# A change to a kernel

A Trainium2 kernel in Tile. Each change is traced through the code before it is run; then its result is given, and at the end why.

## The inputs

From the reference program:

~~~python
kernel_name = 'mk_decoder_postln_d1_seqx_r4_360cb6'
~~~

The reference program's inputs, by name, type and shape:

~~~text
x: float32 [16, 256, 512]
ctx_2048: float32 [16, 256, 512]
mask_Bx1x2048_fk1: float32 [16, 1, 512]
L0_attn_W_in_states: float32 [1024, 512]
L0_attn_W_in_gates: float32 [1024, 512]
L0_attn_conv_w: float32 [1024, 4]
L0_attn_conv_b: float32 [1024]
L0_attn_W_dt: float32 [128, 1024]
L0_attn_W_b: float32 [16, 1024]
L0_attn_W_c: float32 [16, 1024]
L0_attn_W_dtproj: float32 [1024, 128]
L0_attn_b_dtproj: float32 [1024]
L0_attn_A_log: float32 [1024, 16]
L0_attn_D: float32 [1024]
L0_attn_W_out: float32 [512, 1024]
L0_xattn_Wq: float32 [256, 256]
L0_xattn_bq: float32 [256]
L0_xattn_Wk: float32 [256, 256]
L0_xattn_bk: float32 [256]
L0_xattn_Wv: float32 [256, 256]
L0_xattn_bv: float32 [256]
L0_ffn_w_gate_up: float32 [4096, 512]
L0_ffn_w_down: float32 [512, 2048]
~~~

## The kernel

This version passes the check below. Parts that the changes do not touch are left out, as marked.

~~~python
# ... lines 1 to 3 stand in the diff
from concourse import mybir
from concourse.masks import make_identity
from concourse._compat import with_exitstack
F32 = mybir.dt.float32
F32R = mybir.dt.float32r
BF16 = mybir.dt.bfloat16
FP8 = mybir.dt.float8e4
AF = mybir.ActivationFunctionType
ALU = mybir.AluOpType
AX = mybir.AxisListType
PSUM = bass.MemoryType.PSUM
DRAM = bass.MemoryType.DRAM
P = 128
L = 256
H = 512
DI = 1024
NS = 16
NDT = DI // P
NH = 16
HD = 16
F = 2048
G = 2
NEG = 1000000.0
DSC = 0.25
MAGIC = 12582912.0
LN_EPS = 1e-5
Q_EPS = 1e-5
# ... lines 31 to 47 stand in the diff
    nc = tc.nc
    NB = x.shape[0]
    cp = ctx.enter_context(tc.tile_pool(name="const", bufs=1))
    mp = ctx.enter_context(tc.tile_pool(name="mamba", bufs=1))
    ap_ = ctx.enter_context(tc.tile_pool(name="attn", bufs=1))
    ps = ctx.enter_context(tc.tile_pool(name="ps", bufs=1, space=PSUM))
    dr = ctx.enter_context(tc.tile_pool(name="dram", bufs=1, space=DRAM))
    uid = [0]
    def nm(s):
        uid[0] += 1
        return f"{s}_{uid[0]}"
    def after(later, earlier, sync=False):
        k = mybir.DependencyClass.Sync if sync else mybir.DependencyClass.NoSync
        tc.add_manual_dep(later.ins, earlier.ins.name, mybir.DependencyInfo(k, mybir.DependencyReason.DATA), reason="order")
    def const(shape, dt, s):
        return cp.tile(shape, dt, tag=s, name=s)
    def mt(tag, shape, bufs, dt=F32):
        return mp.tile(shape, dt, tag=tag, name=nm(tag), bufs=bufs)
    def at(tag, shape, bufs, dt=F32):
        return ap_.tile(shape, dt, tag=tag, name=nm(tag), bufs=bufs)
    def qk(shape, dt=F32):
# ... lines 69 to 78 stand in the diff
        t, n = BANK[k]
        return ps.tile(shape, F32, tag=t, name=nm(t), bufs=n)
    ident = const([P, P], F32, "ident")
    make_identity(nc, ident)
    dv = const([P, NDT, 23], F32, "dv")
    nc.sync.dma_start(out=dv, in_=dvec)
    cw = const([P, NDT, 5], F32, "cw")
    nc.vector.tensor_scalar(cw, dv[:, :, 0:5], 0.5, None, ALU.mult)
    mhalf = const([P, 2], F32, "mhalf")
    nc.vector.memset(mhalf, -0.5)
    nmag = const([P, 1], F32, "nmag")
# ... lines 90 to 96 stand in the diff
    nc.scalar.activation(al, al, AF.Exp)
    A = const([P, NDT, NB4, NS // NB4], F32, "A")
    for n in range(NB4):
        r = slice(n * DB, (n + 1) * DB)
        src = al[r].rearrange("p t g (n j) -> p (t g) n j", n=NB4)[:, :, n, :]
        nc.vector.tensor_scalar(A[r].rearrange("p t g j -> p (t g) j"), src, -1.0, None, ALU.mult)
    sel = const([P, DB], F32, "sel")
    nc.vector.tensor_reduce(sel, ident.rearrange("p (n d) -> p d n", n=NB4), AX.X, ALU.add)
    dA_t = []
    for i in range(2):
        t = ps.tile([P, 2, L], F32, tag=f"dA{i}", name=f"dA{i}", bufs=1)
        nc.vector.memset(t[:, :, 0:1], 0.0)
        dA_t.append(t)
    dA_i = [0]
    av_t = ps.tile([P, 2, L], F32, tag="av", name="av", bufs=1)
    avl = [None]
    vaug_f = const([P, 4, NH * VW + 16], F32, "vaug")
    nc.gpsimd.memset(vaug_f, 1.0)
    vaug = vaug_f[:, :, : NH * VW].rearrange("p s (h v) -> p s h v", v=VW)
    sq_t = [dr.tile([NH, KROWS, H], F32, tag=f"sq{i}", name=f"sq{i}") for i in range(2)]
# ... lines 117 to 127 stand in the diff
        nc.sync.dma_start(out=msk, in_=mask.rearrange("b o t -> (b o) t"))
        g = qf([NB, H])
        nc.vector.tensor_scalar(g, msk, -1.0, NEG / DSC, ALU.add, ALU.mult)
        for src, rq, rk in ((msk, (0, 1, 2), None), (g, (3, 4, 5), (0, 2, 1))):
            hi = qk([NB, H], F32R)
            nc.scalar.copy(hi, src)
            lo = qk([NB, H], F32R)
            nc.vector.tensor_tensor(lo, src, hi.bitcast(F32), ALU.subtract)
            for r, t in zip(rq, (hi, hi, lo)):
                nc.sync.dma_start(out=mrow_q[r], in_=t.bitcast(F32))
            if rk is not None:
                for r, t in zip(rk, (hi, hi, lo)):
                    nc.sync.dma_start(out=mrow_k[r], in_=t.bitcast(F32))
        o = qk([KROWS, H])
        nc.vector.memset(o, 1.0)
        z = qk([KROWS, H])
# ... lines 144 to 146 left out
        for i in range(2):
            for t_, f_ in ((sq_t[i], z), (sk_t[i], o)):
                for r0, r1 in ((0, 2), (RM + 6, KROWS)):
                    n = r1 - r0
                    nc.sync.dma_start(
                        out=t_[:, r0:r1, :].rearrange("h r t -> r h t"),
                        in_=f_[r0:r1, None, :].broadcast_to([n, NH, H]),
                    )
    gu_q = dr.tile([8, P, 4 * 512], FP8, tag="gu_q", name="gu_q")
    dn_q = dr.tile([4, P, 4 * 512], FP8, tag="dn_q", name="dn_q")
    wsc = const([P, 2], F32, "wsc")
    wiv = const([P, 2], F32, "wiv")
    wst = const([P, 24], F32, "wst")
# ... lines 160 to 166 stand in the diff
        def stat(j):
            w = w_load(j)
            nc.vector.tensor_reduce(wst[:, j : j + 1], w, AX.XY, ALU.add, apply_absolute_value=True)
        def total():
            s2 = at("ws2", [P, 2], 1)
# ... lines 172 to 178 stand in the diff
            nc.vector.tensor_scalar(wsc[:, 1:2], pt[:, 1:2], 1.0 / (F * H), Q_EPS, ALU.mult, ALU.max)
            nc.vector.reciprocal(wiv, wsc)
        def quant(j):
            w = w_load(j)
            c, r = divmod(j, 2)
# ... lines 184 to 190 stand in the diff
        th = [lambda j=j: stat(j) for j in range(24)]
        th.append(total)
        th += [lambda j=j: quant(j) for j in range(24)]
        return th
    def layernorm(r, o):
        st = at("lst", [P, 2, 6], 2)
        mv = at("lmv", [P, 2, 2], 2)
        for i in range(2):
            nc.vector.bn_stats(st[:, i, :], r[:, i, :])
            nc.vector.bn_aggr(mv[:, i, :], st[:, i, :])
        rs = at("lrs", [P, 2], 2)
        nc.gpsimd.tensor_scalar(rs, mv[:, :, 1], LN_EPS, None, ALU.add)
        nc.gpsimd.tensor_tensor(rs, rs, mhalf, ALU.pow)
        nb = at("lnb", [P, 2], 2)
        nc.gpsimd.tensor_tensor(nb, mv[:, :, 0], rs, ALU.mult)
        nc.gpsimd.tensor_scalar(nb, nb, -1.0, None, ALU.mult)
        for i in range(2):
            nc.scalar.activation(o[:, i, :], r[:, i, :], AF.Identity, bias=nb[:, i : i + 1], scale=rs[:, i : i + 1])
    S = [{} for _ in range(NB)]
    def xload(b):
# ... lines 211 to 232 stand in the diff
                for j in (2, 1, 0):
                    s = 3 - j
                    nc.vector.scalar_tensor_tensor(
                        z[:, i, s:], hs[:, i, : L - s], cw[:, d, j : j + 1], z[:, i, s:], ALU.mult, ALU.add
                    )
            if d0 % 4 == 0:
                st["u"][d0 // 4] = mt("u", [P, 4, L], UB)
# ... lines 240 to 322 stand in the diff
            if len(done) < NB4:
                return
            red = mm_ps([P, 512], "E")
            for j in range(NS // NB4):
                for g, (h, _) in enumerate(done):
                    m = nc.tensor.matmul(
                        red[DB * g : DB * g + DB, :L], sel, h[:, j, :], start=j == 0, stop=j == NS // NB4 - 1, tile_position=(0, DB * g)
                    )
                    if j == 0 and g < NB4 - 1:
                        after(m, done[-1][1], True)
            done.clear()
# ... lines 334 to 350 stand in the diff
            if len(pend) > LAG:
# ... lines 352 to 364 stand in the diff
                c = at("ctx", [P, H], 2)
                nc.sync.dma_start(out=c, in_=ctx_in[b, k * P : (k + 1) * P, :])
                st["ctx"].append(c)
            mb = at("mb", [P, H], 1)
            nc.sync.dma_start(out=mb, in_=mask[b].broadcast_to([P, H]))
            st["mb"] = mb
            ms = at("ms", [P, 4], 2)
            nc.sync.dma_start(out=ms, in_=mask[b, 0].rearrange("(k p) -> p k", p=P))
            st["ms"] = ms
            mr = at("mr", [P, 64], 1)
            nc.sync.dma_start(out=mr, in_=mask[b, 0].rearrange("(a e) -> a e", a=8)[None].broadcast_to([16, 8, 64]))
            st["mr"] = mr
            st["so"] = dr.tile([NH, 32, H], F32, tag="so", name=nm("so"), bufs=2)
            st["sr"] = dr.tile([NH, H], F32, tag="sr", name=nm("sr"), bufs=2)
            for dst, src in (("sq", mrow_q), ("sk", mrow_k)):
                nc.sync.dma_start(
                    out=st[dst][:, RM : RM + 6, :],
                    in_=src[:, b, :][None].broadcast_to([NH, 6, H]),
                )
        def split_store(m, p, bcol, dst, slots_hi, slots_lo):
            nc.vector.scalar_tensor_tensor(p, p, bqk_t[:, m, bcol : bcol + 1], st["mb"], ALU.add, ALU.mult)
            hi = qf([P, H], F32R)
# ... lines 387 to 422 stand in the diff
            u = st["u"][d0 // 4][:, d0 % 4 : d0 % 4 + 2, :]
            nc.vector.scalar_tensor_tensor(u, u, 0.5, g, ALU.mult, ALU.mult)
        def outproj_load():
# ... lines 426 to 445 stand in the diff
            for t_, src in ((QS, "sq"), (KS, "sk")):
                nc.sync.dma_start(out=t_, in_=st[src][2 * g : 2 * g + 2].rearrange("h r t -> (h r) t"))
            st[("QS", g)] = (QS, KS)
            st[("mx", g)] = at("mx", [P, G, 4], 3)
        def score(lhs, rhs, j, c):
            rows = slice(KROWS * j, KROWS * (j + 1))
            p = mm_ps([P, 512], "S")
            nc.tensor.matmul(
                p, lhs[rows, c * P : (c + 1) * P].bitcast(F32R), rhs[rows, :].bitcast(F32R), start=True, stop=True
            )
            return p
        def maxima(g):
            QS, KS = st[("QS", g)]
# ... lines 459 to 473 stand in the diff
            for j in range(G):
                if i < NH // G:
                    QS, KS = st[("QS", i)]
                    p = score(QS, KS, j, c)
                    nc.vector.tensor_reduce(st[("mx", i)][:, j, c : c + 1], p, AX.X, ALU.max)
            for j in range(G):
                if g >= 0:
                    QS, KS = st[("QS", g)]
                    p = score(KS, QS, j, c)
                    e = at("pT", [P, G, H], PTB) if j == 0 else e
                    x = nc.scalar.activation(e[:, j, :], p, AF.Exp, scale=DSC)
            if g >= 0:
# ... lines 486 to 488 left out
                for t in range(2):
                    for j in range(G):
                        k = 2 * t + j
                        c0 = (G * g + j) * VW
                        m = nc.tensor.matmul(
                            av[32 * k : 32 * k + 32, :],
                            vaug_f[:, c, c0 : c0 + 32],
                            e[:, j, t * L : (t + 1) * L],
                            start=c == 0,
                            stop=c == 3,
                            tile_position=(0, 32 * k),
                        )
                        if j < G - 1:
                            after(m, x, True)
                        if c == 0 and k == 0 and avl[0] is not None:
                            after(m, avl[0])
                        if c == 0 and k > 0:
                            after(m, first)
                        if k == 0:
# ... lines 508 to 555 stand in the diff
            nc.vector.tensor_reduce(ax, x2, AX.X, ALU.max, apply_absolute_value=True)
            nc.gpsimd.tensor_scalar(ax, ax, Q_EPS, None, ALU.max)
            rx = at("frx", [P, 2], 1)
            nc.vector.reciprocal(rx, ax)
            nc.gpsimd.tensor_scalar(rx, rx, 127.0, None, ALU.mult)
            cc = at("fcc", [P, 2], 2)
            nc.gpsimd.tensor_scalar(cc, ax, wsc[:, 0:1], 1.0 / 127.0, ALU.mult, ALU.mult)
            hc = at("fhc", [P, 2], 2)
            nc.gpsimd.tensor_scalar(hc, cc, 0.5, None, ALU.mult)
# ... lines 565 to 571 stand in the diff
            for k in range(4):
                p = mm_ps([P, 512], "F")
                for t in range(2):
# ... lines 575 to 593 stand in the diff
            for k in range(4):
                nc.tensor.matmul(pb, st["xqT"][:, k, t * P : (t + 1) * P], wb[:, k, :], start=k == 0, stop=k == 3)
            nc.vector.tensor_tensor(hb, hb, pb, ALU.mult)
# ... lines 597 to 603 stand in the diff
            nc.vector.tensor_scalar(am, am, c2, Q_EPS, ALU.mult, ALU.max)
            sh = at("fsh", [P, 1], 1)
            nc.vector.reciprocal(sh, am)
# ... lines 607 to 652 stand in the diff
        k, m = w.shape
        return np.ascontiguousarray(w.reshape(k // P, P, m).transpose(1, 0, 2))
    x = v["x"]
    win = np.concatenate([v["L0_attn_W_in_states"], v["L0_attn_W_in_gates"]], 0)
    wbc = np.concatenate([v["L0_attn_W_b"], v["L0_attn_W_c"]], 0)
    dvec = np.concatenate(
        [
            v["L0_attn_conv_w"],
            v["L0_attn_conv_b"][:, None],
# ... lines 662 to 667 left out
    wqkv = np.concatenate([v["L0_xattn_Wq"], v["L0_xattn_Wk"], v["L0_xattn_Wv"]], 0)
    bqk = np.stack([v["L0_xattn_bq"].reshape(2, P).T, v["L0_xattn_bk"].reshape(2, P).T], 2)
    return [
        ("x", x),
        ("xT", x.transpose(0, 2, 1)),
        ("ctx", v["ctx_2048"]),
        ("mask", v["mask_Bx1x2048_fk1"]),
        ("winT", tile_k(win.T)),
        ("wdtT", tile_k(v["L0_attn_W_dt"].T)),
        ("wbcT", tile_k(wbc.T)),
        ("wdpT", v["L0_attn_W_dtproj"].T),
        ("woutT", tile_k(v["L0_attn_W_out"].T)),
        ("dvec", tile_k(dvec)),
        ("wqkvT", tile_k(wqkv.T)),
        ("bqk", bqk),
        ("bv", v["L0_xattn_bv"][None, :]),
        ("wguT", tile_k(v["L0_ffn_w_gate_up"].T)),
        ("wdnT", tile_k(v["L0_ffn_w_down"].T)),
    ]
def _build(v):
    import numpy as np
    import concourse.bacc as bacc
    nc = bacc.Bacc("TRN2", target_bir_lowering=False, num_devices=1)
    arrays, args = {}, []
    for name, a in _layout(v):
        a = np.ascontiguousarray(a)
        arrays[f"in_{name}"] = a
        args.append(nc.dram_tensor(f"in_{name}", a.shape, mybir.dt.from_np(a.dtype), kind="ExternalInput").ap())
    args.append(nc.dram_tensor("out_0", v["x"].shape, F32, kind="ExternalOutput").ap())
# ... lines 697 to 699 left out
def kernel(**inputs):
    import numpy as np
    from concourse.bass_utils import run_bass_kernel_spmd
    v = {k: np.asarray(a) for k, a in inputs.items()}
# ... lines 704 to 706 left out
~~~

## The check

Each version is built for the chip and then run in the instruction-level simulator with its race detector on. The run must end, and the outputs must be finite and agree with the reference within bounds. A version can fail by a data race, a semaphore race, a deadlock, NaN or inf, wrong values, a read of memory that it has not written, or a refusal by the build. The simulator fills memory that was never written with NaN and refuses most reads of bytes that still belong to an earlier tile. Tile gives a tile its slot at its first write; tiles of one tag take their slots in the order in which the code first writes them, while other ready work may be reordered; a deadlock over slots is found when the kernel is built. The race detector takes semaphore waits and drains, with what follows from them, as order. Queue order serves between TensorE's matmuls and transposes, except in the row-tile case below; on another engine it does not order a compute instruction's write after an earlier compute instruction's read, whatever the distance. It also counts as data races, when nothing orders them, two engines on one PSUM bank and 32-partition quadrant, reads included; two matmuls from different row tiles of one tiling mode into one bank and quadrant; and two Pool instructions in which different Q7 cores both read or both write the same 16 partitions, the cores being counted from each operand's start partition. A wait on an engine's compute instruction covers its earlier compute instructions. Most reads of SBUF or PSUM bytes last written under another tensor's name are refused, padding included.

## Change 1, to the kernel above

~~~diff
--- before.py
+++ after.py
@@ -1,3 +1,4 @@
+import heapq
 from contextlib import ExitStack
 import concourse.bass as bass
 import concourse.tile as tile
@@ -31,17 +32,16 @@
 KROWS = 64
 R0 = 2
 RM = R0 + 3 * HD
-WIN = {'P': (-1.15, -0.888), 'R': (-0.611, -0.455), 'M': (0.0, 0.8), 'T': (0.476, 0.576), 'U': (0.812, 0.912), 'L': (0.991, 1.041), 'K': (0.773, 0.826), 'A': (1.018, 1.938), 'N': (2.099, 2.147), 'F': (2.57, 3.237), 'W': (0.0, 1.0)}
 UB = 4
 BANK = {k: ("mm", 2) for k in "PGOE"} | {k: ("sc", 3) for k in "VXKQSFDW"}
 VW = HD + 1
 NB4 = 4
 DB = P // NB4
-HB = 8
-PTB = 3
-QKB = 10
-F4B = 3
-LAG = 2
+HB = 7
+PTB = 2
+QKB = 8
+LEAD = 0.08
+LAG = 1
 S2 = 2
 @with_exitstack
 def decoder_kernel(ctx, tc, x, xT, ctx_in, mask, winT, wdtT, wbcT, wdpT, woutT, dvec, wqkvT, bqk, bv, wguT, wdnT, out):
@@ -69,10 +69,15 @@
         return ap_.tile(shape, dt, tag="qk", name=nm("qk"), bufs=QKB)
     def qf(shape, dt=F32):
         return ap_.tile(shape, dt, tag="qf", name=nm("qf"), bufs=4)
-    def f4(shape, dt=F32):
-        return ap_.tile(shape, dt, tag="f4", name=nm("f4"), bufs=F4B)
-    def wload(src):
-        w = mp.tile(list(src.shape), F32, tag="wout", name=nm("wout"), bufs=3)
+    heap = []
+    now = [0.0]
+    def at_time(t, f):
+        uid[0] += 1
+        heapq.heappush(heap, (t, uid[0], f))
+    def defer(dt, f):
+        at_time(now[0] + dt, f)
+    def wload(src, tag="wr", bufs=3, dt=F32):
+        w = mp.tile(list(src.shape), dt, tag=tag, name=nm(tag), bufs=bufs)
         nc.sync.dma_start(out=w, in_=src)
         return w
     def mm_ps(shape, k):
@@ -90,7 +95,7 @@
     nc.vector.memset(nmag, -MAGIC)
     pmag = const([P, 1], F32, "pmag")
     nc.vector.memset(pmag, MAGIC)
-    al = mt("h", [P, NDT, NB4, NS], HB)
+    al = mt("s", [P, NDT, NB4, NS], 3)
     for n in range(NB4):
         for g in range(NB4):
             nc.sync.dma_start(out=al[n * DB : (n + 1) * DB, :, g, :], in_=dvec[g * DB : (g + 1) * DB, :, 7:23])
@@ -117,11 +122,9 @@
     sk_t = [dr.tile([NH, KROWS, H], F32, tag=f"sk{i}", name=f"sk{i}") for i in range(2)]
     mrow_q = dr.tile([6, NB, H], F32, tag="mrow_q", name="mrow_q")
     mrow_k = dr.tile([6, NB, H], F32, tag="mrow_k", name="mrow_k")
-    wq = const([P, 2, 256], F32, "wq")
     bqk_t = const([P, 2, 2], F32, "bqk")
     bv_t = const([P, 256], F32, "bvt")
     def setup_mask():
-        nc.sync.dma_start(out=wq, in_=wqkvT[:, :, 0:256])
         nc.sync.dma_start(out=bqk_t, in_=bqk)
         nc.sync.dma_start(out=bv_t, in_=bv.broadcast_to([P, 256]))
         msk = qf([NB, H])
@@ -160,7 +163,7 @@
     def w_load(j):
         c, r = divmod(j, 2)
         src = wguT[:, 2 * r : 2 * r + 2, c * 512 : (c + 1) * 512] if c < 8 else wdnT[:, (c - 8) * 4 + 2 * r : (c - 8) * 4 + 2 * r + 2, :]
-        w = mt("h", [P, 2, 512], HB)
+        w = mt("s", [P, 2, 512], 3)
         nc.sync.dma_start(out=w, in_=src)
         return w
     def setup_w():
@@ -172,7 +175,7 @@
             nc.vector.tensor_reduce(s2[:, 0:1], wst[:, 0:16], AX.X, ALU.add)
             nc.vector.tensor_reduce(s2[:, 1:2], wst[:, 16:24], AX.X, ALU.add)
             pt = mm_ps([P, 512], "W")
-            ones = mt("h", [P, P], HB)
+            ones = mt("s", [P, P], 3)
             nc.vector.memset(ones, 1.0)
             nc.tensor.matmul(pt[:, 0:2], ones, s2, start=True, stop=True)
             nc.vector.tensor_scalar(wsc[:, 0:1], pt[:, 0:1], 1.0 / (2 * F * H), Q_EPS, ALU.mult, ALU.max)
@@ -184,7 +187,7 @@
             k = 0 if c < 8 else 1
             nc.vector.tensor_scalar(w, w, wiv[:, k : k + 1], 1.0, ALU.mult, ALU.min)
             nc.vector.tensor_scalar(w, w, -1.0, MAGIC, ALU.max, ALU.add)
-            q = at("fw", [P, 2, 512], 3, FP8)
+            q = mt("fw", [P, 2, 512], 4, FP8)
             nc.scalar.activation(q, w, AF.Identity, bias=nmag, saturate=False)
             dst = gu_q[c] if c < 8 else dn_q[c - 8]
             nc.sync.dma_start(out=dst[:, r * 1024 : (r + 1) * 1024], in_=q.rearrange("p a b -> p (a b)"))
@@ -211,22 +214,23 @@
         t = mt("xT", [P, 4, L], 2)
         nc.sync.dma_start(out=t, in_=xT[b].rearrange("(k p) l -> p k l", p=P))
         return t
-    def project(ps_t, xt, c0):
+    def win_load(c0):
+        return [wload(winT[:, :, c0 + i * P : c0 + (i + 1) * P], "win", 4) for i in range(2)]
+    def project(ps_t, xt, ws):
         for i in range(2):
-            w = mt("win", [P, 4, P], 3)
-            nc.sync.dma_start(out=w, in_=winT[:, :, c0 + i * P : c0 + (i + 1) * P])
             for k in range(4):
-                nc.tensor.matmul(ps_t[:, i, :], w[:, k, :], xt[:, k, :], start=k == 0, stop=k == 3)
+                nc.tensor.matmul(ps_t[:, i, :], ws[i][:, k, :], xt[:, k, :], start=k == 0, stop=k == 3)
     def prep(b):
         st = S[b]
-        th = []
+        st["u"] = [None, None]
         def load():
             st["xT"] = xload(b)
-            st["u"] = [None, None]
+        def inproj_load(d0):
+            st[("win", d0)] = win_load(d0 * P)
         def inproj(d0):
             hs = mm_ps([P, 2, L], "P")
             z = mt("tmp", [P, 2, L], 2)
-            project(hs, st["xT"], d0 * P)
+            project(hs, st["xT"], st.pop(("win", d0)))
             for i in range(2):
                 d = d0 + i
                 nc.scalar.activation(z[:, i, :], hs[:, i, :], AF.Identity, bias=cw[:, d, 4:5], scale=cw[:, d, 3:4])
@@ -240,83 +244,87 @@
             u = st["u"][d0 // 4][:, d0 % 4 : d0 % 4 + 2, :]
             nc.scalar.activation(hs, z, AF.Tanh)
             nc.vector.scalar_tensor_tensor(u, hs, 1.0, z, ALU.add, ALU.mult)
-        def ts_bc():
+        def ts_load():
+            st["wdt"] = [wload(wdtT[:, d : d + 4, :]) for d in (0, 4)]
+        def bc_load():
+            st["wbc"] = wload(wbcT)
+        def time_step():
             p = mm_ps([P, 512], "P")
             for d in range(NDT):
-                if d % 4 == 0:
-                    wdt = wload(wdtT[:, d : d + 4, :])
-                nc.tensor.matmul(p[:, :L], wdt[:, d % 4, :], st["u"][d // 4][:, d % 4, :], start=d == 0, stop=d == NDT - 1)
+                nc.tensor.matmul(p[:, :L], st["wdt"][d // 4][:, d % 4, :], st["u"][d // 4][:, d % 4, :], start=d == 0, stop=d == NDT - 1)
             ts = mt("ts", [P, L], 1)
             nc.scalar.copy(ts, p[:, :L])
             st["ts"] = ts
-            wbc = wload(wbcT)
+        def bc():
             p2 = mm_ps([P, 512], "P")
             for d in range(NDT):
-                nc.tensor.matmul(p2[:32, :L], wbc[:, d, :], st["u"][d // 4][:, d % 4, :], start=d == 0, stop=d == NDT - 1)
-            bc = mt("tmp", [32, L], 2)
+                nc.tensor.matmul(p2[:32, :L], st["wbc"][:, d, :], st["u"][d // 4][:, d % 4, :], start=d == 0, stop=d == NDT - 1)
+            bc = mt("bc", [32, L], 1)
             nc.scalar.copy(bc, p2[:32, :L])
-            bcd = dr.tile([32, L], F32, tag="bcd", name=nm("bcd"), bufs=2)
-            nc.sync.dma_start(out=bcd, in_=bc)
-            st["bcd"] = bcd
+            st["bcd"] = dr.tile([32, L], F32, tag="bcd", name=nm("bcd"), bufs=2)
+            nc.scalar.dma_start(out=st["bcd"], in_=bc)
         def bcast():
             for k, o in (("B", 0), ("C", NS)):
                 t = mt(k, [P, NS // NB4, L], 2)
                 src = st["bcd"][o : o + NS, :].rearrange("(n j) l -> n (j l)", n=NB4)
                 nc.sync.dma_start(out=t, in_=src[:, None].broadcast_to([NB4, DB, NS // NB4 * L]))
                 st[k] = t
-        def softplus():
-            st["dtd"] = dr.tile([2, NDT, DB, NB4, L], F32, tag="dtd", name=nm("dtd"), bufs=3)
-            xs, es, ls = [], [], []
-            for hf in range(2):
-                X = mt("dt", [P, 4, L], 2)
-                xs.append(X)
-                wdp = wload(wdpT[:, hf * 512 : (hf + 1) * 512])
-                for i2 in range(2):
-                    p = mm_ps([P, 2, L], "P")
-                    for i in range(2):
-                        c = (2 * i2 + i) * P
-                        nc.tensor.matmul(p[:, i, :], wdp[:, c : c + P], st["ts"], start=True, stop=True)
-                    for i in range(2):
-                        d = hf * 4 + 2 * i2 + i
-                        nc.scalar.activation(X[:, 2 * i2 + i, :], p[:, i, :], AF.Identity, bias=dv[:, d, 6:7])
-                e = mt("h", [P, 4, L], HB)
-                es.append(e)
-                nc.scalar.activation(e, X, AF.Abs)
-                nc.scalar.activation(e, e, AF.Exp, scale=-1.0)
-            for hf in range(2):
-                l = mt("h", [P, 4, L], HB)
-                ls.append(l)
-                nc.scalar.activation(l, es[hf], AF.Ln, bias=1.0)
-            for hf in range(2):
-                for i2 in range(2):
-                    s = slice(2 * i2, 2 * i2 + 2)
-                    X, e, l = xs[hf][:, s, :], es[hf][:, s, :], ls[hf][:, s, :]
-                    t = mm_ps([P, 2, L], "P")
-                    nc.scalar.activation(t, e, AF.Identity, bias=1.0)
-                    nc.vector.scalar_tensor_tensor(t, t, 1.0, e, ALU.subtract, ALU.subtract)
-                    nc.vector.scalar_tensor_tensor(t, X, 0.0, t, ALU.max, ALU.subtract)
-                    nc.vector.tensor_tensor(t, t, l, ALU.add)
-                    dtu = mt("dtu", [P, 2, L], 2)
-                    nc.vector.tensor_tensor(dtu, t, st["u"][hf][:, s, :], ALU.mult)
-                    nc.scalar.copy(X, t)
-                    for k, src in ((0, X), (1, dtu)):
-                        for i in range(2):
-                            dst = st["dtd"][k, 4 * hf + 2 * i2 + i].rearrange("c g l -> g c l")
-                            nc.sync.dma_start(out=dst, in_=src[:, i, :])
-        th = [load] + [lambda d=d: inproj(d) for d in range(0, NDT, 2)]
-        return {"P": th, "R": [ts_bc, bcast, softplus]}
+        def dt_load(hf):
+            st[("wdp", hf)] = wload(wdpT[:, hf * 512 : (hf + 1) * 512])
+        def softplus(hf):
+            if hf == 0:
+                st["dtd"] = dr.tile([2, NDT, DB, NB4, L], F32, tag="dtd", name=nm("dtd"), bufs=3)
+            Xf = mt("s", [P, 4, L], 3)
+            wdp = st.pop(("wdp", hf))
+            for i2 in range(2):
+                p = mm_ps([P, 2, L], "P")
+                for i in range(2):
+                    c = (2 * i2 + i) * P
+                    nc.tensor.matmul(p[:, i, :], wdp[:, c : c + P], st["ts"], start=True, stop=True)
+                for i in range(2):
+                    d = hf * 4 + 2 * i2 + i
+                    nc.scalar.activation(Xf[:, 2 * i2 + i, :], p[:, i, :], AF.Identity, bias=dv[:, d, 6:7])
+            ef = mt("s", [P, 4, L], 3)
+            nc.scalar.activation(ef, Xf, AF.Abs)
+            nc.scalar.activation(ef, ef, AF.Exp, scale=-1.0)
+            dst = lambda k, d: st["dtd"][k, d].rearrange("c g l -> g c l")
+            for i2 in range(2):
+                s = slice(2 * i2, 2 * i2 + 2)
+                d = 4 * hf + 2 * i2
+                X, e = Xf[:, s, :], ef[:, s, :]
+                t = mm_ps([P, 2, L], "P")
+                nc.scalar.activation(t, e, AF.Identity, bias=1.0)
+                nc.vector.scalar_tensor_tensor(t, t, 1.0, e, ALU.subtract, ALU.subtract)
+                nc.vector.scalar_tensor_tensor(t, X, 0.0, t, ALU.max, ALU.subtract)
+                nc.scalar.activation(X, e, AF.Ln, bias=1.0)
+                nc.vector.tensor_tensor(t, t, X, ALU.add)
+                nc.vector.tensor_tensor(e, t, st["u"][hf][:, s, :], ALU.mult)
+                nc.scalar.copy(X, t)
+                for i in range(2):
+                    nc.scalar.dma_start(out=dst(0, d + i), in_=X[:, i, :])
+            for d in range(4):
+                nc.sync.dma_start(out=dst(1, 4 * hf + d), in_=ef[:, d, :])
+        for d in range(0, NDT, 2):
+            t = -1.0 + 0.06 * d
+            at_time(b + t - LEAD, lambda d=d: inproj_load(d))
+            at_time(b + t, lambda d=d: inproj(d))
+        at_time(b - 1.0 - LEAD, load)
+        for t, f in (
+            (-0.5 - LEAD, ts_load), (-0.5, time_step), (-0.46 - LEAD, bc_load), (-0.46, bc), (-0.3, bcast),
+            (-0.38 - LEAD, lambda: dt_load(0)), (-0.38, lambda: softplus(0)),
+            (-0.26 - LEAD, lambda: dt_load(1)), (-0.26, lambda: softplus(1)),
+        ):
+            at_time(b + t, f)
     def scan(b):
         st = S[b]
-        th = []
         pend = []
         done = []
-        def fetch(d):
-            st["rep"] = []
+        def fetch(d, g):
             for k, tag in ((0, "dtr"), (1, "dur")):
-                t = mt(tag, [P, NB4, L], 2)
-                src = st["dtd"][k, d].rearrange("c g l -> c (g l)")
-                nc.sync.dma_start(out=t, in_=src[None].broadcast_to([NB4, DB, NB4 * L]))
-                st["rep"].append(t)
+                t = mt(tag, [P, 2, L], 2)
+                src = st["dtd"][k, d, :, g : g + 2, :].rearrange("c g l -> c (g l)")
+                nc.sync.dma_start(out=t, in_=src[None].broadcast_to([NB4, DB, 2 * L]))
+                st[(tag, d, g)] = t
         def tail(job):
             d, hh = job
             done.append((hh, nc.gpsimd.tensor_tensor(hh, hh, st["C"], ALU.mult)))
@@ -334,17 +342,15 @@
             u = st["u"][d // 4][:, d % 4, :]
             nc.vector.scalar_tensor_tensor(u, u, dv[:, d, 5:6], red[:, :L], ALU.mult, ALU.add)
         def unit(d, g):
-            if g == 0:
-                fetch(d)
-            dt, dtu = st["rep"]
+            dt, dtu = (st[(tag, d, g // 2 * 2)][:, g % 2] for tag in ("dtr", "dur"))
             hh = mt("h", [P, NS // NB4, L], HB)
-            nc.gpsimd.tensor_tensor(hh, st["B"], dtu[:, g, None, :].broadcast_to([P, NS // NB4, L]), ALU.mult)
+            nc.gpsimd.tensor_tensor(hh, st["B"], dtu[:, None, :].broadcast_to([P, NS // NB4, L]), ALU.mult)
             for h2 in range(2):
                 t = dA_t[dA_i[0] % 2]
                 dA_i[0] += 1
                 for i in range(2):
                     j = 2 * h2 + i
-                    nc.scalar.activation(t[:, i, 1:], dt[:, g, 1:], AF.Exp, scale=A[:, d, g, j : j + 1])
+                    nc.scalar.activation(t[:, i, 1:], dt[:, 1:], AF.Exp, scale=A[:, d, g, j : j + 1])
                 seg = hh[:, 2 * h2 : 2 * h2 + 2, :].rearrange("p n l -> p (n l)")
                 nc.vector.tensor_tensor_scan(seg, t.rearrange("p n l -> p (n l)"), seg, 0.0, ALU.mult, ALU.add)
             pend.append((d, hh))
@@ -352,13 +358,15 @@
                 tail(pend.pop(0))
         for d in range(NDT):
             for g in range(NB4):
-                th.append(lambda d=d, g=g: unit(d, g))
-        th += [lambda: tail(pend.pop(0))] * LAG
-        return th
+                t = b + (4 * d + g + 0.5) / 32
+                if g % 2 == 0:
+                    at_time(t - 0.05, lambda d=d, g=g: fetch(d, g))
+                at_time(t, lambda d=d, g=g: unit(d, g))
+        for i in range(LAG):
+            at_time(b + (32.5 + i) / 32, lambda: tail(pend.pop(0)))
     def attn(b):
         st = S[b]
         st["sq"], st["sk"] = sq_t[b % 2], sk_t[b % 2]
-        th = []
         def load():
             st["ctx"] = []
             for k in range(2):
@@ -387,36 +395,35 @@
             nc.scalar.copy(hi, p)
             lo = qf([P, H], F32R)
             nc.vector.tensor_tensor(lo, p, hi.bitcast(F32), ALU.subtract)
-            for t, slots in ((hi, slots_hi), (lo, slots_lo)):
+            def store(q, t, slots):
                 for s in slots:
-                    nc.sync.dma_start(
-                        out=dst[m * 8 : m * 8 + 8, R0 + s * HD : R0 + (s + 1) * HD, :],
-                        in_=t.bitcast(F32),
-                    )
-        def kproj():
-            wk = wload(wqkvT[:, :, 256:512])
-            for m in range(2):
-                p = mm_ps([P, 512], "K")
+                    q.dma_start(out=dst[m * 8 : m * 8 + 8, R0 + s * HD : R0 + (s + 1) * HD, :], in_=t.bitcast(F32))
+            store(nc.scalar, hi, slots_hi)
+            defer(0.01, lambda: store(nc.sync, lo, slots_lo))
+        def w_qkv(k):
+            st["wqkv"] = wload(wqkvT[:, :, 256 * k : 256 * k + 256])
+        def kproj(m):
+            p = mm_ps([P, 512], "K")
+            for k in range(2):
+                nc.tensor.matmul(p, st["wqkv"][:, k, m * P : (m + 1) * P], st["ctx"][k], start=k == 0, stop=k == 1)
+            split_store(m, p, 1, st["sk"], (0, 2), (1,))
+        def vproj(s):
+            bvh = bv_t.rearrange("p (h d) -> p h d", h=NH)
+            p = mm_ps([P, 2, 256], "V")
+            for i in range(2):
                 for k in range(2):
-                    nc.tensor.matmul(p, wk[:, k, m * P : (m + 1) * P], st["ctx"][k], start=k == 0, stop=k == 1)
-                split_store(m, p, 1, st["sk"], (0, 2), (1,))
-        def vproj():
-            wv = wload(wqkvT[:, :, 512:768])
-            bvh = bv_t.rearrange("p (h d) -> p h d", h=NH)
-            for s in range(0, 4, 2):
-                p = mm_ps([P, 2, 256], "V")
-                for i in range(2):
-                    for k in range(2):
-                        nc.tensor.matmul(p[:, i, :], st["ctx"][k][:, (s + i) * P : (s + i + 1) * P], wv[:, k, :], start=k == 0, stop=k == 1)
-                for i in range(2):
-                    v = vaug[:, s + i, :, 0:HD]
-                    nc.vector.tensor_tensor(v, p[:, i, :].rearrange("p (h d) -> p h d", h=NH), bvh, ALU.add)
-                    nc.scalar.mul(v, v, st["ms"][:, s + i : s + i + 1])
-        def gate_load():
-            st["xTg"] = xload(b)
+                    nc.tensor.matmul(p[:, i, :], st["ctx"][k][:, (s + i) * P : (s + i + 1) * P], st["wqkv"][:, k, :], start=k == 0, stop=k == 1)
+            for i in range(2):
+                v = vaug[:, s + i, :, 0:HD]
+                nc.vector.tensor_tensor(v, p[:, i, :].rearrange("p (h d) -> p h d", h=NH), bvh, ALU.add)
+                nc.scalar.mul(v, v, st["ms"][:, s + i : s + i + 1])
+        def gate_load(d0):
+            if d0 == 0:
+                st["xTg"] = xload(b)
+            st["wing"] = win_load(DI + d0 * P)
         def gated(d0):
             g = mm_ps([P, 2, L], "G")
-            project(g, st["xTg"], DI + d0 * P)
+            project(g, st["xTg"], st["wing"])
             t = mt("tmp", [P, 2, L], 2)
             nc.scalar.activation(t, g, AF.Tanh, scale=0.5)
             nc.vector.scalar_tensor_tensor(g, t, 1.0, g, ALU.add, ALU.mult)
@@ -426,20 +433,20 @@
             xn = at("xres", [P, 2, H], 3)
             nc.sync.dma_start(out=xn, in_=x[b].rearrange("(k p) h -> p k h", p=P))
             st["x1"] = xn
+        def wout_load(hf):
+            st["wout"] = [wload(woutT[:, 4 * hf + i, :], "wout", 4) for i in range(4)]
         def outproj(hf, lt):
             p = mm_ps([P, 512], "O")
             for i in range(4):
-                w = wload(woutT[:, 4 * hf + i, :])
-                nc.tensor.matmul(p, st["u"][hf][:, i, lt * P : (lt + 1) * P], w, start=i == 0, stop=i == 3)
+                nc.tensor.matmul(p, st["u"][hf][:, i, lt * P : (lt + 1) * P], st["wout"][i], start=i == 0, stop=i == 3)
             nc.vector.tensor_tensor(st["x1"][:, lt, :], p, st["x1"][:, lt, :], ALU.add)
         def ln1():
             layernorm(st["x1"], st["x1"])
-        def qproj():
-            for m in range(2):
-                p = mm_ps([P, 512], "Q")
-                for k in range(2):
-                    nc.tensor.matmul(p, wq[:, k, m * P : (m + 1) * P], st["x1"][:, k, :], start=k == 0, stop=k == 1)
-                split_store(m, p, 0, st["sq"], (0, 1), (2,))
+        def qproj(m):
+            p = mm_ps([P, 512], "Q")
+            for k in range(2):
+                nc.tensor.matmul(p, st["wqkv"][:, k, m * P : (m + 1) * P], st["x1"][:, k, :], start=k == 0, stop=k == 1)
+            split_store(m, p, 0, st["sq"], (0, 1), (2,))
         def fetch(g):
             QS = qk([P, H])
             KS = qk([P, H])
@@ -459,15 +466,16 @@
             mx = st[("mx", g)]
             pt = mm_ps([P, 512], "X")
             nc.tensor.transpose(pt[: G * 4, :P], mx.rearrange("p a b -> p (a b)"), ident)
-            mhl = at("mhl", [G * 4, 2, P], 1, F32R)
+            mhl = at("mhl", [G * 4, 2, P], 2, F32R)
             nc.scalar.mul(mhl[:, 0, :], pt[: G * 4, :P], -1.0)
             nc.vector.scalar_tensor_tensor(
                 mhl[:, 1, :], pt[: G * 4, :P], -1.0, mhl[:, 0, :].bitcast(F32), ALU.mult, ALU.subtract
             )
-            md = dr.tile([G, 2, 4, P], F32, tag="md", name=nm("md"), bufs=4)
-            for j in range(G):
-                nc.sync.dma_start(out=md[j].rearrange("q a t -> a q t"), in_=mhl[4 * j : 4 * j + 4].bitcast(F32))
-            nc.sync.dma_start(out=QS[KROWS - 2 : KROWS + 2], in_=md.rearrange("j q a t -> (j q) (a t)"))
+            def store():
+                for j in range(G):
+                    dst = QS[KROWS * j + (KROWS - 2 if j == 0 else 0) : KROWS * j + (KROWS if j == 0 else 2)]
+                    nc.sync.dma_start(out=dst.rearrange("q (c t) -> c q t", c=4), in_=mhl[4 * j : 4 * j + 4].bitcast(F32))
+            defer(0.03, store)
         def step(i, c):
             g = i - S2
             e = None
@@ -508,48 +516,56 @@
                             first = m
                 avl[0] = m
                 if c == 3:
-                    o = qf([P, L])
+                    o = at("o", [P, L], 2)
                     nc.scalar.copy(o, av)
                     for t in range(2):
                         dst = st["so"][G * g : G * g + G, :, t * L : (t + 1) * L]
-                        nc.sync.dma_start(out=dst.rearrange("h r t -> (h r) t"), in_=o[64 * t : 64 * t + 64, :])
-            if c == 3:
-                if i < NH // G:
-                    maxima(i)
-                if i + 1 < NH // G:
-                    fetch(i + 1)
+                        nc.scalar.dma_start(out=dst.rearrange("h r t -> (h r) t"), in_=o[64 * t : 64 * t + 64, :])
+            if c == 3 and i < NH // G:
+                maxima(i)
+            if c == 0 and i + 1 < NH // G:
+                fetch(i + 1)
+        def norm_sums():
+            st["sm"] = at("sm", [P, 64], 1)
+            nc.sync.dma_start(out=st["sm"], in_=st["so"][:, HD, :].rearrange("h (a e) -> h a e", a=8))
+        def norm_scale():
+            rc = at("rc", [P, 64], 1)
+            nc.vector.reciprocal(rc, st["sm"])
+            nc.gpsimd.tensor_tensor(rc, rc, st["mr"], ALU.mult)
+            defer(0.01, lambda: nc.sync.dma_start(out=st["sr"].rearrange("h (a e) -> (h a) e", a=8), in_=rc))
+        def norm_load():
+            st["no"] = []
+            for m in range(2):
+                oc, rb = qf([P, H]), qf([P, H])
+                nc.sync.dma_start(out=oc, in_=st["so"][8 * m : 8 * m + 8, 0:HD, :])
+                nc.sync.dma_start(out=rb, in_=st["sr"][8 * m : 8 * m + 8, :][:, None, :].broadcast_to([8, HD, H]))
+                st["no"].append((oc, rb))
         def norm():
-            so = st["so"]
-            sm = at("sm", [P, 64], 1)
-            nc.sync.dma_start(
-                out=sm, in_=so[:, HD, :].rearrange("h (a e) -> h a e", a=8)
-            )
-            rc = at("rc", [P, 64], 1)
-            nc.vector.reciprocal(rc, sm)
-            nc.vector.tensor_tensor(rc, rc, st["mr"], ALU.mult)
-            nc.sync.dma_start(out=st["sr"].rearrange("h (a e) -> (h a) e", a=8), in_=rc)
             x1 = st["x1"]
-            for m in range(2):
-                oc = qk([P, H])
-                nc.sync.dma_start(out=oc, in_=so[8 * m : 8 * m + 8, 0:HD, :])
-                rb = qk([P, H])
-                nc.sync.dma_start(
-                    out=rb, in_=st["sr"][8 * m : 8 * m + 8, :][:, None, :].broadcast_to([8, HD, H])
-                )
+            for m, (oc, rb) in enumerate(st["no"]):
                 nc.gpsimd.tensor_tensor(oc, oc, rb, ALU.mult)
                 nc.gpsimd.tensor_tensor(x1[:, m, :], oc, x1[:, m, :], ALU.add)
             layernorm(x1, x1)
             st["x2"] = x1
-        def half(hf):
-            return [lambda d=d: gated(d) for d in (4 * hf, 4 * hf + 2)] + [lambda: outproj(hf, 0), lambda: outproj(hf, 1)]
-        t0 = [gate_load, outproj_load] + half(0)
-        t1 = half(1)
-        kq = [load, kproj]
-        th += [vproj, lambda: fetch(0)] + [lambda i=i, c=c: step(i, c) for i in range(NH // G + S2) for c in range(4)]
-        return {"T": t0, "U": t1, "L": [ln1, qproj], "K": kq, "A": th, "N": [norm]}
+        for hf, t in ((0, 0.56), (1, 1.03)):
+            for i in range(2):
+                at_time(b + t + 0.06 * i - LEAD, lambda d=4 * hf + 2 * i: gate_load(d))
+                at_time(b + t + 0.06 * i, lambda d=4 * hf + 2 * i: gated(d))
+                at_time(b + t + 0.12 + 0.06 * i, lambda hf=hf, i=i: outproj(hf, i))
+            at_time(b + t + 0.1 - LEAD, lambda hf=hf: wout_load(hf))
+        for t, f in (
+            (0.5, outproj_load),
+            (0.9 - LEAD, load), (0.9 - LEAD, lambda: w_qkv(1)), (0.9, lambda: kproj(0)), (0.94, lambda: kproj(1)),
+            (1.27, ln1), (1.28 - LEAD, lambda: w_qkv(0)), (1.28, lambda: qproj(0)), (1.3, lambda: qproj(1)),
+            (1.38 - LEAD, lambda: w_qkv(2)), (1.38, lambda: vproj(0)), (1.4, lambda: vproj(2)), (1.36, lambda: fetch(0)),
+            (2.42, norm_sums), (2.48, norm_scale), (2.52, norm_load), (2.58, norm),
+        ):
+            at_time(b + t, f)
+        for i in range(NH // G + S2):
+            for c in range(4):
+                at_time(b + 1.42 + 0.096 * i + 0.024 * c, lambda i=i, c=c: step(i, c))
     def ffn(b):
         st = S[b]
-        th = []
         def quant_in():
             x2 = st["x2"]
             ax = at("fax", [P, 2], 1)
@@ -565,7 +581,7 @@
             c2 = at("fc2", [P, 2], 2)
             nc.gpsimd.tensor_tensor(c2, hc, cc, ALU.mult)
             st["hc"], st["c2"] = hc, c2
-            xq = f4([P, 2, H])
+            xq = mt("s", [P, 2, H], 3)
             for t in range(2):
                 nc.scalar.activation(xq[:, t, :], x2[:, t, :], AF.Identity, bias=pmag, scale=rx[:, t : t + 1])
             xqT = at("xqT", [P, 4, L], 1, BF16)
@@ -575,19 +591,18 @@
                     nc.tensor.transpose(p[:, t * P : (t + 1) * P], xq[:, t, k * P : (k + 1) * P], ident)
                 nc.scalar.activation(xqT[:, k, :], p[:, :L], AF.Identity, bias=nmag)
             st["xqT"] = xqT
+        def up_load(c):
+            st["wu"] = [wload(gu_q[4 * k + c].rearrange("p (a b) -> p a b", a=4), "fw", 4, FP8) for k in range(2)]
         def up(t, c):
-            if c == 0:
-                st["hq"] = [None, None]
+            if c == 0 and t == 0:
+                st["hq"] = [[None, None], [None, None]]
             if c % 2 == 0:
-                st["hq"][c // 2] = f4([P, 2, 512])
-            wa = at("fw", [P, 4, 512], 3, FP8)
-            nc.sync.dma_start(out=wa.rearrange("p a b -> p (a b)"), in_=gu_q[c])
-            wb = at("fw", [P, 4, 512], 3, FP8)
-            nc.sync.dma_start(out=wb.rearrange("p a b -> p (a b)"), in_=gu_q[4 + c])
+                st["hq"][t][c // 2] = at("hq", [P, 2, 512], 4)
+            wa, wb = st["wu"]
             pa = mm_ps([P, 512], "F")
             for k in range(4):
                 nc.tensor.matmul(pa, st["xqT"][:, k, t * P : (t + 1) * P], wa[:, k, :], start=k == 0, stop=k == 3)
-            hb = st["hq"][c // 2][:, c % 2, :]
+            hb = st["hq"][t][c // 2][:, c % 2, :]
             nc.scalar.activation(hb, pa, AF.Tanh, scale=st["hc"][:, t : t + 1])
             nc.vector.scalar_tensor_tensor(hb, hb, 1.0, pa, ALU.add, ALU.mult)
             pb = mm_ps([P, 512], "F")
@@ -597,7 +612,7 @@
         def quant_h(t):
             am2 = at("fam2", [P, 2], 1)
             for q in range(2):
-                nc.vector.tensor_reduce(am2[:, q : q + 1], st["hq"][q], AX.XY, ALU.max, apply_absolute_value=True)
+                nc.vector.tensor_reduce(am2[:, q : q + 1], st["hq"][t][q], AX.XY, ALU.max, apply_absolute_value=True)
             am = at("fam", [P, 1], 1)
             nc.vector.tensor_reduce(am, am2, AX.X, ALU.max)
             c2 = st["c2"][:, t : t + 1]
@@ -607,46 +622,52 @@
             nc.vector.tensor_scalar(sh, sh, c2, 127.0, ALU.mult, ALU.mult)
             od = at("fod", [P, 1], 2)
             nc.vector.tensor_scalar(od, am, wsc[:, 1:2], 1.0 / 127.0, ALU.mult, ALU.mult)
-            st["od"] = od
+            st[("od", t)] = od
             for q in range(2):
-                hb = st["hq"][q]
+                hb = st["hq"][t][q]
                 nc.scalar.activation(hb, hb, AF.Identity, bias=pmag, scale=sh)
-        def down(t):
-            hT = f4([P, 16, P], BF16)
+        def flip(t):
+            hT = mt("s", [P, 16, P], 3, BF16)
             for q in range(4):
                 p = mm_ps([P, 512], "D")
                 for i in range(4):
-                    nc.tensor.transpose(p[:, i * P : (i + 1) * P], st["hq"][q // 2][:, q % 2, i * P : (i + 1) * P], ident)
+                    nc.tensor.transpose(p[:, i * P : (i + 1) * P], st["hq"][t][q // 2][:, q % 2, i * P : (i + 1) * P], ident)
                 nc.scalar.activation(hT[:, 4 * q : 4 * q + 4, :].rearrange("p a b -> p (a b)"), p, AF.Identity, bias=nmag)
+            st[("hT", t)] = hT
+        def down_load():
+            st["wd"] = [wload(dn_q[q].rearrange("p (a b) -> p a b", a=4), "fw", 4, FP8) for q in range(4)]
+        def down(t):
+            hT = st[("hT", t)]
             p = mm_ps([P, 512], "D")
             for q in range(4):
-                w = at("fw", [P, 4, 512], 3, FP8)
-                nc.sync.dma_start(out=w.rearrange("p a b -> p (a b)"), in_=dn_q[q])
                 for i in range(4):
-                    nc.tensor.matmul(p, hT[:, 4 * q + i, :], w[:, i, :], start=q + i == 0, stop=q == 3 and i == 3)
+                    nc.tensor.matmul(p, hT[:, 4 * q + i, :], st["wd"][q][:, i, :], start=q + i == 0, stop=q == 3 and i == 3)
             x2 = st["x2"]
-            nc.vector.scalar_tensor_tensor(x2[:, t, :], p, st["od"], x2[:, t, :], ALU.mult, ALU.add)
+            nc.vector.scalar_tensor_tensor(x2[:, t, :], p, st[("od", t)], x2[:, t, :], ALU.mult, ALU.add)
         def fin():
             layernorm(st["x2"], st["x2"])
-            nc.sync.dma_start(out=out[b].rearrange("(k p) h -> p k h", p=P), in_=st["x2"])
-        th.append(quant_in)
-        for t in range(2):
-            for c in range(4):
-                th.append(lambda t=t, c=c: up(t, c))
-            th += [lambda t=t: quant_h(t), lambda t=t: down(t)]
-        th.append(fin)
-        return th
-    def place(name, b, th):
-        t0, t1 = WIN[name]
-        return [(b + t0 + (t1 - t0) * (k + 0.5) / len(th), f) for k, f in enumerate(th)]
-    seq = [(-0.7, setup_mask)]
+            defer(0.03, lambda: nc.sync.dma_start(out=out[b].rearrange("(k p) h -> p k h", p=P), in_=st["x2"]))
+        for c in range(4):
+            at_time(b + 2.72 + 0.1 * c - LEAD, lambda c=c: up_load(c))
+            for t in range(2):
+                at_time(b + 2.72 + 0.1 * c + 0.05 * t, lambda t=t, c=c: up(t, c))
+        for t, f in (
+            (2.65, quant_in), (3.07, lambda: quant_h(0)), (3.13 - LEAD, down_load), (3.12, lambda: flip(0)), (3.14, lambda: quant_h(1)),
+            (3.2, lambda: down(0)), (3.24, lambda: flip(1)), (3.3, lambda: down(1)), (3.36, fin),
+        ):
+            at_time(b + t, f)
+    at_time(-0.7, setup_mask)
     for b in range(NB):
-        streams = {**prep(b), "M": scan(b), **attn(b), "F": ffn(b)}
-        for name, th in streams.items():
-            seq += place(name, b, th)
-    seq += place("W", 0, setup_w())
-    for _, f in sorted(seq, key=lambda e: e[0]):
-        f()
+        prep(b)
+        scan(b)
+        attn(b)
+        ffn(b)
+    for k, f in enumerate(setup_w()):
+        at_time((k + 0.5) / 49, f)
+    with tc.manual_schedule(engines={mybir.EngineType.SP}):
+        while heap:
+            now[0], _, f = heapq.heappop(heap)
+            f()
 def _layout(v):
     import numpy as np
     def tile_k(w):
~~~

### Trace

1. Inventory, in diff order.
   - The `WIN` table goes. HB 8→7, PTB 3→2, QKB 10→8, LAG 2→1, and LEAD = 0.08 is new.
   - A heap of timed closures replaces the sorted `seq`, and `f4` goes. `wload` now takes a tag, with tag "wr" and 3 slots by default.
   - `al`, `w_load`, `ones`, softplus, `xq` and `hT` move to tag "s" (3 slots). "fw" becomes a 4-slot tag in `mp`.
   - `wq` goes. Loads are split from their uses: `win` (4 slots), `wr`, `wout` (4 slots), `fw`.
   - `fetch` in the scan takes half a block. `bc` gets its own tag.
   - Attention: `st["wqkv"]` and `st["wing"]` are each one key. `md` goes and the maxima go straight into QS. `norm` is split in four.
   - FFN: `st["wu"]`, `hq` (4 slots), `("od", t)`, `("hT", t)`.
   - At the end everything runs under `tc.manual_schedule(engines={mybir.EngineType.SP})`.

2. What the last hunk means. Closures run in heap order, ties going by `uid`, so that is the order of the code. With SP named as manually scheduled, the `nc.sync` DMAs keep that order. An SP DMA that waits for a slot then holds back every later SP DMA. The test for each tag is whether the old tile's last reader is traced before the new tile's SP write, or at least needs no later SP DMA.

3. Tag "win", 4 slots, 2 per load. Fractional load times are 0.92 (inproj 0), 0.95 (gate 4), 0.01 (gate 6), 0.04, 0.16, 0.28, 0.48, 0.54. The load at 0.01 takes the slots of the one at 0.92, read at 0.00. The load at 0.04 comes after the gate at 0.03. No slot cycle arises here.

4. The contents under `st["wing"]`. `at_time(b + t + 0.06 * i - LEAD, ... gate_load(d))` gives 0.48 and 0.54 for hf = 0, while `gated(0)` is at 0.56. `gate_load(2)` has already replaced `st["wing"]`, so `project(g, st["xTg"], st["wing"])` gives `gated(0)` the columns of d0 = 2. The same happens for d0 = 4 (loads at 0.95 and 1.01, use at 1.03). These are wrong, finite values, for certain if the run gets that far.

5. `st["wu"]`: `up_load(1)` is at 2.74 and `up(1, 0)` at 2.77, so `up(1, 0)` takes the weights of c = 1. This is a second wrong value.

6. `st["wqkv"]`: `w_qkv(2)` stands at 1.38 − 0.08 and `qproj(1)` at 1.3. In units of 2^-52 above 1, the difference rounds to 1351079888211148 and 1.3 is 1351079888211149. For b = 0, `w_qkv(2)` therefore runs first and `qproj(1)` uses Wv. This is a third.

7. "wr", 3 slots: loads at 0.42 (two), 0.46, 0.54, 0.66, 0.82, 0.20, 0.30, with uses 0.08 to 0.12 later. The load at 0.54 takes a slot of `wdt`, read at 0.50, and the one at 0.66 takes the other. The slots hold.

8. "fw": `down_load` at 3.05 wants four slots, two of them held by the weights of c = 3, read by `up(1, 3)` at 3.07. SP waits for a reader traced later. That reader needs `xqT` and weights already loaded and a PSUM slot, but no SP DMA traced after the wait, so PE can run it while SP waits. This wait can end.

9. "qk", 8 slots: `fetch(i + 1)` at step i, c = 0 reuses the pair of g = i − 3, last read at step i − 1, c = 3. The next batch's `fetch(0)` at 2.36 follows the last step at 1.42 + 0.864 + 0.072 = 2.356. "qf", 4 slots: `norm_load` takes all four at 2.52 and `norm` reads them at 2.58; `split_store` falls at fractions 0.28, 0.30, 0.90, 0.94. Both tags close.

10. The single-slot loads of `attn.load`, which runs at b + 0.82. `mb` is last read by `qproj(1)` at b + 1.30, before b + 1.82, so it closes. `mr = at("mr", [P, 64], 1)` is written by `nc.sync.dma_start(out=mr, ...)` in the same closure. Its only reader is `nc.gpsimd.tensor_tensor(rc, rc, st["mr"], ALU.mult)` in `norm_scale`, at b + 2.48.

11. Can the `mr` wait end, as the `fw` wait can? For b = 0, `mr` is written at 0.82 and read at 2.48. For b = 1 the SP write of `mr` comes at 1.82 and needs that one slot. `norm_scale` of b = 0 needs `rc`, made from `st["sm"]`, which `nc.sync.dma_start(out=st["sm"], ...)` loads at 2.42, on SP behind the write at 1.82. The `so` data that `sm` reads also needs the QS and KS fetches issued on SP after 1.82: step 5 starts at 1.90 and fetches pair 6. So SP waits for GpSimd, GpSimd waits for `sm`, and `sm` waits behind SP. The cycle needs only NB ≥ 2.

12. Does the former code close it? There `mr` also crossed (about 1.8 against a norm at about 2.1), but SP was not held to code order and the `mr` load could be put back. `manual_schedule` takes that freedom away. NB is `x.shape[0]`, which is 16 by the input list, and `sq_t[b % 2]` and the staging across batches fit that.

13. Other long-lived tiles. `xres`, 3 slots: from 0.5 to 3.39, next owner of the slot at 3.5. `u`, 4 slots: hf 1 is reused at 1.24 after the `outproj` at 1.21. `B` and `C`, 2 slots: reuse at b + 1.7, last read near b + 1.03. `xT`: the `xTg` of b is read until 1.09 and its slot is next wanted at 1.48. These close.

14. The new store of maxima: `dst.rearrange("q (c t) -> c q t", c=4)` puts QS's partitions in the second dim of an SBUF-side DMA. The Trainium skill's DMA page says that such a pattern builds but mis-addresses, since the partition comes from dim 0 only, and that neuron-cc rejects the plain transposed form. Whether this build refuses it the printed lines do not show. It is another fault, possibly met at tracing.

15. Weighing. The cycle over the single `mr` slot is met while the kernel is built, before any value is computed. It is certain once SP keeps code order and there are two batches. Behind it stand the overwritten `wing`, `wu` and `wqkv`, which would give wrong values if the build got through, and the QS pattern, which could bring a refusal. The forecast is a deadlock over the `mr` slot, found at build.

Verdict before the run: it deadlocks (chance of passing: 3 in 100).

### Result

The version deadlocked.

~~~text
DeadlockException: Deadlock detected!
Tile mr_3118_2498 (needed by I-2499, InstDMACopy from kernel.py::383) is waiting for a slot of tag 'mr' of pool 'attn' (bufs=1); all of that tag's slots are held by mr_2829_1249.
If the tiles on a line above must be live at the same time, raise bufs= for their tag or give some of them another tag.
  line 725, in kernel: nc, arrays = _build(v)
  line 718, in _build: with tile.TileContext(nc, schedule_with_timeline_sim=True) as tc:
~~~

## Trying a fix

Steps 10 and 11: mr_3118_2498, needed by I-2499, waits for the one slot held by mr_2829_1249. Loading `mr` in `norm_sums`, just before its reader, costs no space. The faults of steps 4, 5, 6 and 14 are mended too, and step 8's wait is removed.

~~~diff
--- before.py
+++ after.py
@@ -380,7 +380,4 @@
             nc.sync.dma_start(out=ms, in_=mask[b, 0].rearrange("(k p) -> p k", p=P))
             st["ms"] = ms
-            mr = at("mr", [P, 64], 1)
-            nc.sync.dma_start(out=mr, in_=mask[b, 0].rearrange("(a e) -> a e", a=8)[None].broadcast_to([16, 8, 64]))
-            st["mr"] = mr
             st["so"] = dr.tile([NH, 32, H], F32, tag="so", name=nm("so"), bufs=2)
             st["sr"] = dr.tile([NH, H], F32, tag="sr", name=nm("sr"), bufs=2)
@@ -402,9 +399,9 @@
             defer(0.01, lambda: store(nc.sync, lo, slots_lo))
         def w_qkv(k):
-            st["wqkv"] = wload(wqkvT[:, :, 256 * k : 256 * k + 256])
+            st[("wqkv", k)] = wload(wqkvT[:, :, 256 * k : 256 * k + 256])
         def kproj(m):
             p = mm_ps([P, 512], "K")
             for k in range(2):
-                nc.tensor.matmul(p, st["wqkv"][:, k, m * P : (m + 1) * P], st["ctx"][k], start=k == 0, stop=k == 1)
+                nc.tensor.matmul(p, st[("wqkv", 1)][:, k, m * P : (m + 1) * P], st["ctx"][k], start=k == 0, stop=k == 1)
             split_store(m, p, 1, st["sk"], (0, 2), (1,))
         def vproj(s):
@@ -413,5 +410,5 @@
             for i in range(2):
                 for k in range(2):
-                    nc.tensor.matmul(p[:, i, :], st["ctx"][k][:, (s + i) * P : (s + i + 1) * P], st["wqkv"][:, k, :], start=k == 0, stop=k == 1)
+                    nc.tensor.matmul(p[:, i, :], st["ctx"][k][:, (s + i) * P : (s + i + 1) * P], st[("wqkv", 2)][:, k, :], start=k == 0, stop=k == 1)
             for i in range(2):
                 v = vaug[:, s + i, :, 0:HD]
@@ -421,8 +418,8 @@
             if d0 == 0:
                 st["xTg"] = xload(b)
-            st["wing"] = win_load(DI + d0 * P)
+            st[("wing", d0)] = win_load(DI + d0 * P)
         def gated(d0):
             g = mm_ps([P, 2, L], "G")
-            project(g, st["xTg"], st["wing"])
+            project(g, st["xTg"], st.pop(("wing", d0)))
             t = mt("tmp", [P, 2, L], 2)
             nc.scalar.activation(t, g, AF.Tanh, scale=0.5)
@@ -446,5 +443,5 @@
             p = mm_ps([P, 512], "Q")
             for k in range(2):
-                nc.tensor.matmul(p, st["wqkv"][:, k, m * P : (m + 1) * P], st["x1"][:, k, :], start=k == 0, stop=k == 1)
+                nc.tensor.matmul(p, st[("wqkv", 0)][:, k, m * P : (m + 1) * P], st["x1"][:, k, :], start=k == 0, stop=k == 1)
             split_store(m, p, 0, st["sq"], (0, 1), (2,))
         def fetch(g):
@@ -474,6 +471,7 @@
             def store():
                 for j in range(G):
-                    dst = QS[KROWS * j + (KROWS - 2 if j == 0 else 0) : KROWS * j + (KROWS if j == 0 else 2)]
-                    nc.sync.dma_start(out=dst.rearrange("q (c t) -> c q t", c=4), in_=mhl[4 * j : 4 * j + 4].bitcast(F32))
+                    r = KROWS * j + (KROWS - 2 if j == 0 else 0)
+                    for c in range(4):
+                        nc.sync.dma_start(out=QS[r : r + 2, c * P : (c + 1) * P], in_=mhl[4 * j + c : 4 * j + c + 1].bitcast(F32))
             defer(0.03, store)
         def step(i, c):
@@ -527,4 +525,7 @@
                 fetch(i + 1)
         def norm_sums():
+            mr = at("mr", [P, 64], 1)
+            nc.sync.dma_start(out=mr, in_=mask[b, 0].rearrange("(a e) -> a e", a=8)[None].broadcast_to([16, 8, 64]))
+            st["mr"] = mr
             st["sm"] = at("sm", [P, 64], 1)
             nc.sync.dma_start(out=st["sm"], in_=st["so"][:, HD, :].rearrange("h (a e) -> h a e", a=8))
@@ -593,5 +594,5 @@
             st["xqT"] = xqT
         def up_load(c):
-            st["wu"] = [wload(gu_q[4 * k + c].rearrange("p (a b) -> p a b", a=4), "fw", 4, FP8) for k in range(2)]
+            st[("wu", c)] = [wload(gu_q[4 * k + c].rearrange("p (a b) -> p a b", a=4), "fw", 4, FP8) for k in range(2)]
         def up(t, c):
             if c == 0 and t == 0:
@@ -599,5 +600,5 @@
             if c % 2 == 0:
                 st["hq"][t][c // 2] = at("hq", [P, 2, 512], 4)
-            wa, wb = st["wu"]
+            wa, wb = st[("wu", c)]
             pa = mm_ps([P, 512], "F")
             for k in range(4):
@@ -653,5 +654,5 @@
                 at_time(b + 2.72 + 0.1 * c + 0.05 * t, lambda t=t, c=c: up(t, c))
         for t, f in (
-            (2.65, quant_in), (3.07, lambda: quant_h(0)), (3.13 - LEAD, down_load), (3.12, lambda: flip(0)), (3.14, lambda: quant_h(1)),
+            (2.65, quant_in), (3.07, lambda: quant_h(0)), (3.09, down_load), (3.12, lambda: flip(0)), (3.14, lambda: quant_h(1)),
             (3.2, lambda: down(0)), (3.24, lambda: flip(1)), (3.3, lambda: down(1)), (3.36, fin),
         ):
~~~

Each `mr` write at b + 2.42 now follows the previous batch's read at b + 1.48, so SP waits for nothing behind it. Keys by d0, c and k keep each weight with its use, and the slot counts stay. `down_load` at 3.09 follows `up(1, 3)`. The new risk is the maxima store, now eight DMAs per pair from one partition to two. SBUF does not grow, but a space refusal or a race may have been hidden. A pass is likelier than not. Chance of passing: 66 in 100.

The patched version passed the check.

The pass confirms that the ring over `mr` is gone. The patch cures the fault for the check; it gives up the early load of `mr`, issues `down_load` at 3.09 in place of 3.05, and stores the maxima with eight DMAs per pair in place of two. A second `mr` slot would be another place to mend, at 256 bytes more per partition. The keys, the maxima store and the move of `down_load` were not tested alone, and the patched version was not run on a chip.

## Why change 1 failed

A slot is free only after the old tile's last access, here its last reader, which is how Tile releases a tile. A DMA queue held to code order turns that wait into one for everything behind it, here also for the load of `sm` that the reader needs. Before the change `mr` also had one slot, but SP was not manually scheduled, so its other DMAs were free to be reordered.

On a chip. The build stops while the instructions are being ordered, so no program exists and nothing reaches a chip.

The trace in hindsight. The forecast was right; steps 10 and 11 decided it, and the message confirms the tag. That SP's order closes the ring is read from the code.

Steps 7 and 9 hold. Step 12 on the former kernel's freedom is an inference.

Steps 4, 5, 6 and 14 name further faults. The patched version mends them together with the deadlock, so no run shows what any of them would have done alone. It also moves `down_load` to 3.09, after `up(1, 3)` at 3.07, so whether the wait of step 8 can end was not run.

To carry over. When a change pins a DMA queue to code order, check for each tile loaded on it that every DMA on that queue which the tile's last reader needs, directly or through other instructions, is traced before the write that takes the tile's slot again. A last reader that is itself a DMA on that queue must also stand before that write; a reader on an engine that is not held to code order may be traced later. A `bufs=1` tile loaded well over a batch before its use is the first to test.
